# Final residual add moved from the Vector engine to an accumulating DMA over pre-stored output rows

A Trainium2 kernel in raw Bass, reviewed for correctness before it was run.

## The reference

~~~python
import numpy as np
import jax
import jax.numpy as jnp
def _softmax(x, axis=-1):
    return jax.nn.softmax(x, axis=axis)
def _gelu(x):
    return jax.nn.gelu(x, approximate=True)
def _silu(x):
    return jax.nn.silu(x)
def _sigmoid(x):
    return jax.nn.sigmoid(x)
def _layernorm(x, axis=-1, eps=1e-05):
    m = jnp.mean(x, axis=axis, keepdims=True)
    v = jnp.var(x, axis=axis, keepdims=True)
    return (x - m) / jnp.sqrt(v + eps)
def _scatter_add(tgt, idx, src, axis=0):
    return tgt.at[idx].add(src)
def _segment_sum(src, seg, n):
    return jax.ops.segment_sum(src, seg, n)
kernel_name = 'mk_gnn_ffn_d1_gnn_r32_e99859'
def setup_inputs(seed: int=0):
    np.random.seed(seed)
    _w = jnp.asarray
    def _rec_inputs():
        import jax
        import jax.numpy as jnp
        _gk = jax.random.key(seed)
        x = -0.0002117 + 1 * jax.random.normal(jax.random.fold_in(_gk, 1), (10000, 512), jnp.float32)
        _s = jax.random.randint(jax.random.fold_in(_gk, 2), (5000,), 0, 10000, jnp.int32)
        _d = jax.random.randint(jax.random.fold_in(_gk, 3), (5000,), 0, 10000, jnp.int32)
        _loop = jnp.arange(10000, dtype=jnp.int32)
        src = jnp.concatenate([_s, _d, _loop])
        dst = jnp.concatenate([_d, _s, _loop])
        _o = jnp.argsort(dst, stable=True)
        src = src[_o]
        dst = dst[_o]
        return (x, src, dst)
    x, src, dst = _rec_inputs()
    def _L0_gnn_setup():
        import jax, jax.numpy as jnp
        import numpy as np
        N_NODES = 50000
        N_EDGES = 25000
        IN_C = 512
        HID_C = 512
        def _sage_layer(x, src, dst, Wl, bl, Wr, a):
            n = x.shape[0]
            msg = x[src]
            agg = jax.ops.segment_sum(msg, dst, num_segments=n)
            deg = jax.ops.segment_sum(jnp.ones((src.shape[0],), x.dtype), dst, num_segments=n)
            agg = agg / jnp.maximum(deg, 1.0)[:, None]
            out = agg @ Wl + bl + x @ Wr
            return jnp.where(out >= 0, out, a * out)
        key = jax.random.key(seed)
        ks = jax.random.split(key, 16)
        x = jax.random.normal(ks[0], (N_NODES, IN_C), dtype=jnp.float32)
        edge_index = jax.random.randint(ks[1], (2, N_EDGES), 0, N_NODES, dtype=jnp.int64)
        inp = {'x': x, 'edge_index': edge_index}
        dims = [(IN_C, HID_C), (HID_C, HID_C), (HID_C, HID_C)]
        for i, (ci, co) in enumerate(dims):
            s = 1.0 / np.sqrt(ci)
            inp[f'Wl{i}'] = jax.random.uniform(ks[2 + 4 * i], (ci, co), jnp.float32, -s, s)
            inp[f'bl{i}'] = jax.random.uniform(ks[3 + 4 * i], (co,), jnp.float32, -s, s)
            inp[f'Wr{i}'] = jax.random.uniform(ks[4 + 4 * i], (ci, co), jnp.float32, -s, s)
            inp[f'a{i}'] = jnp.full((co,), 0.25, dtype=jnp.float32)
        return inp
    _L0_gnn_all = _L0_gnn_setup()
    _L0_gnn_in = {k: v for k, v in _L0_gnn_all.items() if k in ('Wl0', 'bl0', 'Wr0', 'a0', 'Wl1', 'bl1', 'Wr1', 'a1', 'Wl2', 'bl2', 'Wr2', 'a2')}
    del _L0_gnn_all
    def _L0_ffn_setup():
        import jax, jax.numpy as jnp
        import numpy as np
        B, T, D, F, E, K = (8, 1024, 512, 64, 8, 2)
        def _moe_forward(x, Wr, br, W1, b1, W2, b2):
            Bx, Tx, Dx = x.shape
            xf = x.reshape(-1, Dx)
            logits = xf @ Wr + br
            probs = jax.nn.softmax(logits, axis=-1)
            vals, idx = jax.lax.top_k(probs, K)
            cw = (jax.nn.one_hot(idx, E, dtype=x.dtype) * vals[..., None]).sum(axis=1)
            def body(acc, params):
                W1e, b1e, W2e, b2e, cwe = params
                h = jax.nn.relu(xf @ W1e + b1e)
                y = h @ W2e + b2e
                return (acc + cwe[:, None] * y, None)
            out, _ = jax.lax.scan(body, jnp.zeros_like(xf), (W1, b1, W2, b2, cw.T))
            return out.reshape(Bx, Tx, Dx)
        key = jax.random.key(seed)
        k0, k1, k2, k3 = jax.random.split(key, 4)
        s_d = 1.0 / np.sqrt(D)
        s_f = 1.0 / np.sqrt(F)
        return {'x': jax.random.normal(k0, (B, T, D), jnp.float32), 'Wr': jax.random.uniform(k1, (D, E), jnp.float32, -s_d, s_d), 'br': jnp.zeros((E,), jnp.float32), 'W1': jax.random.uniform(k2, (E, D, F), jnp.float32, -s_d, s_d), 'b1': jnp.zeros((E, F), jnp.float32), 'W2': jax.random.uniform(k3, (E, F, D), jnp.float32, -s_f, s_f), 'b2': jnp.zeros((E, D), jnp.float32)}
    _L0_ffn_all = _L0_ffn_setup()
    _L0_ffn_in = {k: v for k, v in _L0_ffn_all.items() if k in ('Wr', 'br', 'W1', 'b1', 'W2', 'b2')}
    del _L0_ffn_all
    return {'x': x, 'src': src, 'dst': dst, 'L0_gnn_Wl0': _L0_gnn_in['Wl0'], 'L0_gnn_bl0': _L0_gnn_in['bl0'], 'L0_gnn_Wr0': _L0_gnn_in['Wr0'], 'L0_gnn_a0': _L0_gnn_in['a0'], 'L0_gnn_Wl1': _L0_gnn_in['Wl1'], 'L0_gnn_bl1': _L0_gnn_in['bl1'], 'L0_gnn_Wr1': _L0_gnn_in['Wr1'], 'L0_gnn_a1': _L0_gnn_in['a1'], 'L0_gnn_Wl2': _L0_gnn_in['Wl2'], 'L0_gnn_bl2': _L0_gnn_in['bl2'], 'L0_gnn_Wr2': _L0_gnn_in['Wr2'], 'L0_gnn_a2': _L0_gnn_in['a2'], 'L0_ffn_Wr': _L0_ffn_in['Wr'], 'L0_ffn_br': _L0_ffn_in['br'], 'L0_ffn_W1': _L0_ffn_in['W1'], 'L0_ffn_b1': _L0_ffn_in['b1'], 'L0_ffn_W2': _L0_ffn_in['W2'], 'L0_ffn_b2': _L0_ffn_in['b2']}
def reference(x, src, dst, L0_gnn_Wl0, L0_gnn_bl0, L0_gnn_Wr0, L0_gnn_a0, L0_gnn_Wl1, L0_gnn_bl1, L0_gnn_Wr1, L0_gnn_a1, L0_gnn_Wl2, L0_gnn_bl2, L0_gnn_Wr2, L0_gnn_a2, L0_ffn_Wr, L0_ffn_br, L0_ffn_W1, L0_ffn_b1, L0_ffn_W2, L0_ffn_b2):
    import jax
    import jax.numpy as jnp
    def _L0_gnn_ref(x, edge_index, Wl0, bl0, Wr0, a0, Wl1, bl1, Wr1, a1, Wl2, bl2, Wr2, a2):
        import jax, jax.numpy as jnp
        import numpy as np
        N_NODES = 50000
        N_EDGES = 25000
        IN_C = 512
        HID_C = 512
        def _sage_layer(x, src, dst, Wl, bl, Wr, a):
            n = x.shape[0]
            msg = x[src]
            agg = jax.ops.segment_sum(msg, dst, num_segments=n)
            deg = jax.ops.segment_sum(jnp.ones((src.shape[0],), x.dtype), dst, num_segments=n)
            agg = agg / jnp.maximum(deg, 1.0)[:, None]
            out = agg @ Wl + bl + x @ Wr
            return jnp.where(out >= 0, out, a * out)
        src, dst = (edge_index[0], edge_index[1])
        x = _sage_layer(x, src, dst, Wl0, bl0, Wr0, a0)
        x = _sage_layer(x, src, dst, Wl1, bl1, Wr1, a1)
        x = _sage_layer(x, src, dst, Wl2, bl2, Wr2, a2)
        return x
    def _L0_ffn_ref(x, Wr, br, W1, b1, W2, b2):
        import jax, jax.numpy as jnp
        import numpy as np
        B, T, D, F, E, K = (8, 1024, 512, 64, 8, 2)
        def _moe_forward(x, Wr, br, W1, b1, W2, b2):
            Bx, Tx, Dx = x.shape
            xf = x.reshape(-1, Dx)
            logits = xf @ Wr + br
            probs = jax.nn.softmax(logits, axis=-1)
            vals, idx = jax.lax.top_k(probs, K)
            cw = (jax.nn.one_hot(idx, E, dtype=x.dtype) * vals[..., None]).sum(axis=1)
            def body(acc, params):
                W1e, b1e, W2e, b2e, cwe = params
                h = jax.nn.relu(xf @ W1e + b1e)
                y = h @ W2e + b2e
                return (acc + cwe[:, None] * y, None)
            out, _ = jax.lax.scan(body, jnp.zeros_like(xf), (W1, b1, W2, b2, cw.T))
            return out.reshape(Bx, Tx, Dx)
        return _moe_forward(x, Wr, br, W1, b1, W2, b2)
    edge_index = jnp.stack([src, dst])
    x = x + _L0_gnn_ref(_layernorm(x, axis=-1), edge_index, L0_gnn_Wl0, L0_gnn_bl0, L0_gnn_Wr0, L0_gnn_a0, L0_gnn_Wl1, L0_gnn_bl1, L0_gnn_Wr1, L0_gnn_a1, L0_gnn_Wl2, L0_gnn_bl2, L0_gnn_Wr2, L0_gnn_a2)
    x = x + _L0_ffn_ref(_layernorm(x, axis=-1)[None], L0_ffn_Wr, L0_ffn_br, L0_ffn_W1, L0_ffn_b1, L0_ffn_W2, L0_ffn_b2)[0]
    return x
_drawn_inputs = setup_inputs
def setup_inputs(seed=0):
    import zlib
    import numpy as np
    out = dict(_drawn_inputs(seed))
    spreads = {'L0_gnn_a0': (0.25, 0.6),
     'L0_gnn_a1': (0.25, 0.6),
     'L0_gnn_a2': (0.25, 0.6),
     'L0_ffn_br': (0.0, 0.1),
     'L0_ffn_b1': (0.0, 0.635),
     'L0_ffn_b2': (0.0, 0.1)}
    factors = {'L0_gnn_bl0': 7.775, 'L0_gnn_bl1': 4.666, 'L0_gnn_bl2': 2.689}
    for name, (base, spread) in spreads.items():
        noise = np.random.default_rng([zlib.crc32(name.encode()), seed]).standard_normal(out[name].shape)
        drawn = base * np.exp(spread * noise) if base else spread * noise
        out[name] = jnp.asarray(drawn.astype(out[name].dtype))
    for name, factor in factors.items():
        out[name] = (out[name] * factor).astype(out[name].dtype)
    return out
~~~

## The kernel before

This version passed the check below.

Parts that the change does not touch are left out, as marked.

~~~python
from contextlib import ExitStack
import concourse.bass as bass
from concourse import mybir
ALU = mybir.AluOpType
ACT = mybir.ActivationFunctionType
AX = mybir.AxisListType
F32 = mybir.dt.float32
F32R = mybir.dt.float32r
BF16 = mybir.dt.bfloat16
I32 = mybir.dt.int32
U32 = mybir.dt.uint32
P = 128
EPS = 1e-5
FAR = 1 << 22
STEP = 2.0 ** 12
UNDER = 1.0 - 2.0 ** -13
FIRST, LATE = 3, 9
RING = 8
AWAY = 26
def at(i, c, ring):
    return i * ring + c, c % ring, i + c // ring
def build(nc, x, src, dst, Wl, bl, Wr, al, Wg, bg, W1, b1, W2, b2, out):
    N, D = x.shape
    E = src.shape[0]
    X = W1.shape[0]
    F = W1.shape[2]
    C = D // P
    LAYERS = len(Wl)
    NT = -(-N // P)
    ET = -(-E // P)
    ER = E - (ET - 1) * P
    NR = N - (NT - 1) * P
    PAIRS = NT // 2
    assert D == 512 and X * F == 512 and X == 8 and NT == 2 * PAIRS + 1 and ET == 4 * PAIRS + 1
    EB = ET - P
    ZERO = ET * P
    BLOCKS = [(0, P), (1, EB)]
    def uses(slot):
        return PAIRS + (slot == 0)
    y_d = nc.dram_tensor("y_rows", (NT * P, D), F32, kind="Internal").ap()
    s_d = nc.dram_tensor("sum_rows", (ET * P + 1, D), F32, kind="Internal").ap()
    z_d = nc.dram_tensor("z_rows", (AWAY * P, D), F32, kind="Internal").ap()
    b2_d = nc.dram_tensor("b2_rows", (4 * X, D), F32, kind="Internal").ap()
    with ExitStack() as ctx:
        def sb(name, shape, dt=F32):
            return ctx.enter_context(nc.sbuf_tensor(name, shape, dt))
        def pb(name, shape, dt=F32):
            return ctx.enter_context(nc.psum_tensor(name, shape, dt))
        def sem(name):
            return ctx.enter_context(nc.semaphore(name))
# ... lines 51 to 53 left out
        res = sb("res", [P, NT, D])
        wz_at = nc.sbuf_base
        wz = sb("wz", [P, C, D])
        rows_at = nc.sbuf_base
# ... lines 58 to 80 left out
        LG, EX, TOP, CW, HIGH, LOW = (X * k for k in (0, 1, 2, 3, 4, 6))
        STAT, MEAN, VAR, RSTD, SHIFT, LOWEST, SUM, INV, IDX, TOPW = 0, 6, 7, 8, 9, 10, 11, 12, 13, 15
        op = sb("op", [P, 2, 8])
        LO, HI, DST, START, HEAD, BEGUN, NEXT, PREV = range(8)
# ... lines 85 to 88 left out
        cwT = nc.alloc_sbuf_tensor_at("cwT", [P, 2, P], F32R, offset=lists_at)
        highs = nc.alloc_sbuf_tensor_at("highs", [P, 4, D], F32R, offset=hw_at)
        up_raw = nc.alloc_sbuf_tensor_at("up_raw", [P, C, D], F32, offset=res_at)
        up_high = nc.alloc_sbuf_tensor_at("up_high", [P, C, D], F32R, offset=res_at)
        up_low = nc.alloc_sbuf_tensor_at("up_low", [P, C, D], F32R, offset=res_at + 16 * D)
        up_cross = nc.alloc_sbuf_tensor_at("up_cross", [P, C, D], F32R, offset=res_at + 32 * D)
        wg2 = nc.alloc_sbuf_tensor_at("wg2", [P, C, 2 * X], F32R, offset=res_at + 48 * D)
        twos = nc.alloc_sbuf_tensor_at("twos", [P, P], F32R, offset=res_at + 48 * D + 4 * P)
        b1s = nc.alloc_sbuf_tensor_at("b1s", [P, D], F32R, offset=res_at + 52 * D)
        b1raw, b1high = res[:, 24, :], res[:, 25, :]
        two_rows = res[:, 12, 2 * P:2 * P + 1]
        down_raw = nc.alloc_sbuf_tensor_at("down_raw", [P, C, D], F32, offset=res_at + 56 * D)
        down_high = nc.alloc_sbuf_tensor_at("down_high", [P, C, D], F32R, offset=res_at + 56 * D)
        down_low = nc.alloc_sbuf_tensor_at("down_low", [P, C, D], F32R, offset=res_at + 72 * D)
        down_cross = nc.alloc_sbuf_tensor_at("down_cross", [P, C, D], F32R, offset=res_at + 88 * D)
        h_high = nc.alloc_sbuf_tensor_at("h_high", [P, D], F32R, offset=wz_at)
        h_low = nc.alloc_sbuf_tensor_at("h_low", [P, D], F32R, offset=wz_at + 4 * D)
        h_cross = nc.alloc_sbuf_tensor_at("h_cross", [P, D], F32R, offset=wz_at + 8 * D)
        xhs = nc.alloc_sbuf_tensor_at("xhs", [P, 2, D], F32R, offset=wy_at)
        xls = nc.alloc_sbuf_tensor_at("xls", [P, 2, D], F32R, offset=wy_at + 8 * D)
        xcs = nc.alloc_sbuf_tensor_at("xcs", [P, 2, D], F32R, offset=hw_at)
        b2s = nc.alloc_sbuf_tensor_at("b2s", [P, D], F32R, offset=hw_at + 8 * D)
        avec = nc.alloc_sbuf_tensor_at("avec", [P, D], F32, offset=hw_at + 12 * D)
        wy = nc.alloc_sbuf_tensor_at("wy", [P, C, D], F32, offset=wy_at)
        w_high = nc.alloc_sbuf_tensor_at("w_high", [P, C, D], F32R, offset=wy_at)
        w_low = nc.alloc_sbuf_tensor_at("w_low", [P, C, D], F32R, offset=wz_at)
        w_part = nc.alloc_sbuf_tensor_at("w_part", [P, C, D], F32R, offset=outs_at)
        w_cross = nc.alloc_sbuf_tensor_at("w_cross", [P, C, D], F32R, offset=hw_at)
        x_high = nc.alloc_sbuf_tensor_at("x_high", [P, D], F32R, offset=hTs_at)
        x_low = nc.alloc_sbuf_tensor_at("x_low", [P, D], F32R, offset=bvec_at)
        x_cross = nc.alloc_sbuf_tensor_at("x_cross", [P, 2, D], F32R, offset=outs_at + 8 * D)
        lows = nc.alloc_sbuf_tensor_at("lows", [P, RING, D], F32R, offset=rows_at)
        sel = nc.alloc_sbuf_tensor_at("sel", [P, 4, P], F32R, offset=hTs_at)
        lower, ones, first = (hTs[:, 0, k, :] for k in range(3))
        onehot = hTs1.bitcast(BF16).rearrange("p (g n) -> p g n", g=4)
        mendM = hTs1[:, 0:2 * ET].rearrange("p (b t) -> p b t", b=2)
        openlo = [hTs1[:, 320:320 + P], outs[:, 3, 320:320 + P]]
# ... lines 126 to 145 left out
        psS = [pb(f"psS{s}", [P, D]) for s in range(2)]
        psH = pb("psH", [P, D])
        psM = pb("psM", [P, D])
        def psZ(l, s):
            return (psY[s] if l == 0 else (psH, psM)[s])[:, :]
        ids_pad = sem("ids_pad")
        ids_in = sem("ids_in")
# ... lines 153 to 194 left out
        y_st = sems("y_st", 2)
        var_in = sems("var_in", 2)
        rstd_in = sems("rstd_in", 2)
        shift_in = sems("shift_in", 2)
# ... lines 199 to 220 left out
        cw_sb = sems("cw_sb", 2)
        hT_ps = sems("hT_ps", 2)
        o_ps = sems("o_ps", 2)
        o_sb = sems("o_sb", 2)
        o_st = sems("o_st", 2)
        z_st = sem("z_st")
        z_back = sem("z_back")
        ex_in = sem("ex_in")
        ex_set = sem("ex_set")
        hid_high = sem("hid_high")
        hid_low = sem("hid_low")
        hid_cross = sem("hid_cross")
        down_ps = sem("down_ps")
        down_wide = sem("down_wide")
        top_set = sem("top_set")
        gchain = sem("gchain")
        cw_made = sem("cw_made")
        pad_set = sem("pad_set")
        block = ctx.enter_context(nc.Block())
        def all_turns(eng, signals, rounds, step=1):
            for slot, s in enumerate(signals):
                eng.wait_ge(s, rounds * uses(slot) * step)
        def turns(eng, n, fresh):
            if fresh:
                yield 0
            with eng.Fori(1 if fresh else 0, n) as i:
                yield i
        def each_pair(eng, step, fresh):
            for i in turns(eng, PAIRS, fresh):
                for c in range(2):
                    step(i, c)
            step(PAIRS, 0)
        def span(eng, first, last):
            if eng is nc.tensor:
                yield from range(first, last)
            else:
                with eng.Fori(first, last) as i:
                    yield i
# ... lines 259 to 283 left out
        START_SLOT = (1, 0)
        MEND_SLOT = (2, 3)
        def stored(eng, b, l):
            for g in range(4):
                n = P // 4 if b == 0 else uses(g)
                eng.wait_ge(seg_st[g], 16 * (l * uses(g) + n))
        def two_on(edges):
            return [(i, c + 2) for i, c in edges if not (isinstance(i, int) and 4 * i + c + 2 >= ET)]
        def rows_of(t, n=P):
            return slice(t * P, t * P + n) if isinstance(t, int) else bass.ds(t * P, n)
        def kept(t, n=P):
            return res[0:n, t, :] if isinstance(t, int) else res[0:n, bass.ds(t, 1), :].rearrange("p a d -> p (a d)")
        def part(t, c):
            if isinstance(t, int):
                return res[:, t, c * P:(c + 1) * P]
            return res[:, bass.ds(t, 1), c * P:(c + 1) * P].rearrange("p a n -> p (a n)")
        def col(table, t):
            return table[:, t:t + 1] if isinstance(t, int) else table[:, bass.ds(t, 1)]
        def node_of(k):
            return k + AWAY if k < NT - AWAY else k - (NT - AWAY)
        def place(k):
            return k + AWAY if k < NT - AWAY else k - (NT - AWAY) + AWAY
        def load_x(eng, i, c, ring, read, rounds, signal):
            t, s, n = at(i, c, 2)
            eng.wait_ge(read[s], rounds * uses(s) + n)
            r = NR if isinstance(t, int) and t == NT - 1 else P
            eng.dma_start(ring[0:r, s, :], x[rows_of(t, r)]).then_inc(signal[s], 16)
        @block.sync
        def _(sp):
# ... lines 313 to 316 left out
            def store_y(i, c, k):
                t, s, n = at(i, c, 2)
                sp.wait_ge(y_sb[s], k * uses(s) + n + 1)
                sp.dma_start(y_d[rows_of(t)], outs[:, s, :]).then_inc(y_st[s], 16)
            sp.wait_ge(ids_pad, 2)
            for name, v in (("src", src), ("dst", dst)):
# ... lines 323 to 341 left out
            sp.dma_start(b2_d, b2s[0:4 * X, :].bitcast(F32)).then_inc(b2_st, 16)
            def load_own(k):
                t, s, n = node_of(k), k % 2, k // 2
                sp.wait_ge(var_in[s], uses(s) + n)
                r = NR if t == NT - 1 else P
                sp.dma_start(outs[0:r, s, :], x[rows_of(t, r)]).then_inc(xe_in[s], 16)
            def make_room():
                for a in range(0, AWAY, 2):
# ... lines 350 to 359 left out
            for l in range(LAYERS):
# ... lines 361 to 366 left out
                        sp.wait_ge(seg_ps[START_SLOT[b]], (l + 1) * uses(START_SLOT[b]))
                    sp.dma_start(rows[0:r, START_SLOT[b], :], starts_d[b * P:b * P + r]).then_inc(mend_in[b], 16)
                for g in range(4):
                    sp.wait_ge(seg_ps[g], (l + 1) * uses(g))
                if l + 1 < LAYERS:
                    load_w(wy, Wl[l + 1], wy_in)
                else:
                    load_row(avec, al[l], avec_in)
                    sp.wait_ge(b2_st, 16)
                    sp.wait_ge(pad_set, 2)
                    sp.dma_start(b2s[0:4 * X, :].bitcast(F32), b2_d).then_inc(b2_back, 16)
                if l + 1 == LAYERS:
                    sp.wait_ge(mend_st, 32 * LAYERS)
                    for k in range(4):
                        load_own(k)
                all_turns(sp, z_sb, l + 1)
                if l + 1 < LAYERS:
                    each_pair(sp, lambda i, c: store_y(i, c, l + 1), True)
            def store_out(k):
                t, s, n = node_of(k), k % 2, k // 2
                r = NR if t == NT - 1 else P
                sp.wait_ge(o_sb[s], n + 1)
                sp.dma_start(out[rows_of(t, r)], kept(place(k), r)).then_inc(o_st[s], 16)
            def bring_back(j):
                for s in range(2):
                    sp.wait_ge(o_st[s], 16 * (j + 1))
                a = 2 * j
                sp.dma_start(res[:, AWAY + a:AWAY + a + 2, :], z_d[a * P:(a + 2) * P].rearrange("(t p) d -> p t d", p=P))\
                  .then_inc(z_back, 16)
            for k in range(4, NT):
                load_own(k)
                if k >= 6:
                    store_out(k - 6)
                j = k - AWAY - 4
                if 0 <= j < AWAY // 2:
                    bring_back(j)
            for k in range(NT - 6, NT):
                store_out(k)
            all_turns(sp, o_st, 1, 16)
            sp.wait_ge(zero_st, 16)
        @block.gpsimd
        def _(pool):
            pool.memset(int_rows("src", 1), 0).then_inc(ids_pad, 1)
            pool.memset(int_rows("dst", 1), -1).then_inc(ids_pad, 1)
            load_x(pool, 0, 0, rows, xn_ready, 0, x_in)
            load_x(pool, 0, 1, rows, xn_ready, 0, x_in)
            pool.iota(iota[:, :], pattern=[[1, P]], base=0, channel_multiplier=0,
                      allow_small_or_imprecise_dtypes=True).then_inc(const_set, 1)
            pool.memset(ident[:, :], 0.0).then_inc(const_set, 1)
            pool.memset(hTs0[:, 0:2 * P], 1.0).then_inc(const_set, 1)
            pool.memset(hTs0[:, 2 * P:3 * P], 0.0).then_inc(const_set, 1)
            pool.memset(zeros[0:1, :], 0.0).then_inc(zero_set, 1)
            pool.wait_ge(const_set, 4)
            pool.affine_select(out=ident[:, :], in_=ident[:, :], compare_op=ALU.not_equal, fill=1.0, base=0,
                               pattern=[[-1, P]], channel_multiplier=1).then_inc(const_set, 1)
            pool.affine_select(out=lower, in_=lower, compare_op=ALU.is_gt, fill=0.0, base=0,
# ... lines 423 to 430 left out
            def rstd(i, c, k):
                t, s, n = at(i, c, 2)
                pool.wait_ge(var_in[s], k * uses(s) + n + 1)
                pool.tensor_tensor(st[:, s, RSTD:RSTD + 1], st[:, s, VAR:VAR + 1], half, ALU.pow)\
                    .then_inc(rstd_in[s], 1)
# ... lines 436 to 450 left out
            def gather_node(i, c, l, read=xn_ready):
                t, s, n = at(i, c, 2)
                pool.wait_ge(read[s], (uses(s) if read is var_in else (l + 1) * uses(s)) + n)
                pool.indirect_dma_start(out=rows[:, s, :], out_offset=None, in_=s_d,
                                        in_offset=bass.IndirectOffsetOnAxis(ap=col(nodeI, t), axis=0),
                                        bounds_check=ZERO).then_inc(node_in[s], 16)
            for l in range(LAYERS):
# ... lines 458 to 465 left out
                for b, r in BLOCKS:
                    stored(pool, b, l)
                    g = MEND_SLOT[b]
                    pool.wait_ge(seg_ps[g], (l + 1) * uses(g))
                    last = P * P - 1 if b == 0 else ZERO
                    pool.indirect_dma_start(out=rows[0:r, g, :], out_offset=None, in_=s_d[0:last + 1],
                                            in_offset=bass.IndirectOffsetOnAxis(ap=ixf[0:r, b:b + 1], axis=0),
# ... lines 473 to 489 left out
            def gather_own(k, read, rounds):
                s, n = k % 2, k // 2
                pool.wait_ge(read[s], rounds * uses(s) + n)
                pool.indirect_dma_start(out=rows[:, s, :], out_offset=None, in_=s_d,
                                        in_offset=bass.IndirectOffsetOnAxis(ap=col(nodeI, node_of(k)), axis=0),
                                        bounds_check=ZERO).then_inc(node_in[s], 16)
            def scale_shift(k):
# ... lines 497 to 501 left out
            def gates(k):
                s, n = k % 2, k // 2
                def gate(a):
                    return sm[:, s, a:a + X]
                pool.wait_ge(top_set, k + 1)
                for a, j in ((LG, 0), (EX, 1)):
                    pool.tensor_scalar(gate(a), iota[:, 0:X], st[:, s, IDX + j:IDX + j + 1], st[:, s, TOPW + j:TOPW + j + 1],
                                       ALU.is_equal, ALU.mult).then_inc(gchain, 1)
                pool.wait_ge(hg_sb[s], n)
                pool.wait_ge(cw_set[s], n)
                pool.wait_ge(gchain, 2 * (k + 1))
                pool.tensor_tensor(gate(CW), gate(LG), gate(EX), ALU.add).then_inc(cw_made, 1)
            gather_own(0, xn_ready, LAYERS)
            gather_own(1, xn_ready, LAYERS)
            scale_shift(0)
            gather_own(2, var_in, 1)
            scale_shift(1)
            gather_own(3, var_in, 1)
            for k in range(NT):
                gates(k)
                if k + 2 < NT:
                    scale_shift(k + 2)
                if k + 4 < NT:
                    gather_own(k + 4, var_in, 1)
        @block.tensor
        def _(pe):
            def transposes(dest, tile, signal=None):
                for c in range(C):
                    mm = pe.transpose(dest[:, c * P:(c + 1) * P], tile[:, c * P:(c + 1) * P], ident[:, :])
                if signal is not None:
                    mm.then_inc(signal, 1)
            def turn_lists():
                pe.wait_ge(rows_set, 1)
                for b, r in BLOCKS:
                    for k, name in enumerate(("src", "lo", "hi", "head")):
                        mm = pe.transpose(psS[b][:, k * P:k * P + r], flt_rows(name, b)[0:r, :], ident[0:r, 0:r])
                    mm.then_inc(lists_ps, 1)
            def x_transpose(i, c, k):
                t, s, n = at(i, c, 2)
                pe.wait_ge(xn_ready[s], k * uses(s) + n + 1)
                pe.wait_ge(xT_kept[s], k * uses(s) + n)
                transposes(psT[s], rows[:, 2 + s, :], xT_ps[s])
            def kept_product(dest, t, w, signal):
# ... lines 545 to 575 left out
            def count(i, c, start=False):
                t, g, n = at(i, c, 4)
                pe.wait_ge(oh_set[g], 2 * (n + 1))
                pe.matmul(psH[:, 0:NT], onehot[:, g, 0:P], onehot[:, g, P:P + NT], start=start, stop=True,
                          skip_group_check=True).then_inc(oh_used[g], 1)
            def first_dense():
# ... lines 582 to 619 left out
            def plan_counts():
# ... lines 621 to 624 left out
                for b, r in BLOCKS:
                    mm = pe.transpose(psH[:, (1 + b) * P:(1 + b) * P + r], openlo[b][0:r, :], ident[0:r, 0:r])
                mm.then_inc(plan_ps, 1)
            def plan_heads():
# ... lines 629 to 751 left out
            def down_parts(k):
                s, n = k % 2, k // 2
                if k > 0:
                    pe.wait_ge(o_sb[1 - s], (k - 1) // 2 + 1)
                pe.wait_ge(hid_high, k + 1)
                for q in range(C):
# ... lines 758 to 764 left out
            def down_across(k):
# ... lines 766 to 772 left out
                pe.matmul(psH[:, :], cwT[:, s, :], b2s[:, :], start=False, stop=True, skip_group_check=True)\
                  .then_inc(o_ps[s], 1)
            x_turn(0)
            all_turns(pe, z_sb, LAYERS)
# ... lines 777 to 797 left out
        def _(act):
            def copy(o, i_, signal):
                act.activation(o, i_, ACT.Copy).then_inc(signal, 1)
            def keep_xT(i, c, k):
# ... lines 802 to 816 left out
            def take_y(i, c, k):
                t, s, n = at(i, c, 2)
                act.wait_ge(y_ps[s], k * uses(s) + n + 1)
                act.wait_ge(y_st[s], 16 * (k * uses(s) + n))
                copy(outs[:, s, :], psY[s][:, :], y_sb[s])
            def high(i, c, l):
                t, g, n = at(i, c, 4)
                act.wait_ge(edge_in[t % RING], landed(t, l))
                act.wait_ge(seg_ps[g], l * uses(g) + n)
                copy(highs[:, g, :], rows[:, t % RING, :], hi_set[g])
            def take_sums(i, c, l):
                t, g, n = at(i, c, 4)
                act.wait_ge(seg_ps[g], l * uses(g) + n + 1)
                act.wait_ge(seg_st[g], 16 * (l * uses(g) + n))
                copy(outs[:, g, :], psS[g % 2][:, :], seg_sb[g])
            def load_z(l):
                for q in range(C):
# ... lines 834 to 836 left out
            def store_sums(i, c, l):
                t, g, n = at(i, c, 4)
                act.wait_ge(seg_sb[g], l * uses(g) + n + 1)
                act.dma_start(s_d[rows_of(t)], outs[:, g, :]).then_inc(seg_st[g], 16)
            act.wait_ge(acol_set, 1)
            for l in range(LAYERS):
# ... lines 843 to 847 left out
                if l == 0:
                    for i in turns(act, PAIRS, True):
                        for c in range(2):
                            keep_xT(i, c + 1, 0)
                            take_y(i, c, 0)
                else:
                    keep_xT(0, 1, l)
                    def tile(i, c):
# ... lines 856 to 905 left out
                                        scale=sm[:, s, CW + e:CW + e + 1])
                g_.then_inc(hg_sb[s], 1)
            def norm(k):
                s, n = k % 2, k // 2
                act.wait_ge(shift_in[s], n + 1)
                act.activation(rows[:, 2 + s, :], kept(place(k)), ACT.Identity, scale=st[:, s, RSTD:RSTD + 1],
                               bias=st[:, s, SHIFT:SHIFT + 1]).then_inc(xn_ready[s], 1)
            def h_top(k):
                s, n = k % 2, k // 2
                act.wait_ge(down_ps, k)
                act.wait_ge(hT_ps[s], n + 1)
                act.activation(h_high[:, :], psS[0][:, :], ACT.Copy, scale=UNDER).then_inc(hid_high, 1)
                act.wait_ge(o_ps[s], n)
                act.wait_ge(cw_ps[s], n + 1)
                copy(cwT[0:4 * X, s, :], psS[1][0:4 * X, 0:P], cw_sb[s])
            def widen_down(k):
                act.wait_ge(down_ps, k + 1)
                act.activation(psH[:, :], psH[:, :], ACT.Copy, scale=1.0 + 1.0 / STEP).then_inc(down_wide, 1)
            act.wait_ge(mend_add, 2 * LAYERS)
            act.wait_ge(pad_set, 2)
            norm(0)
            x_top(0)
            for k in range(NT):
                if k >= 2:
                    h_top(k - 2)
                if k + 1 < NT:
                    norm(k + 1)
                if k >= 1:
                    gated(k - 1)
                exps(k)
                up_wide(k)
                if k + 1 < NT:
                    x_top(k + 1)
                if k >= 2:
                    widen_down(k - 2)
            h_top(NT - 2)
            gated(NT - 1)
            widen_down(NT - 2)
            h_top(NT - 1)
            widen_down(NT - 1)
        @block.vector
        def _(dve):
            done = [0]
            def link(ins):
                done[0] += 1
                ins.then_inc(vchain, 1)
                dve.wait_ge(vchain, done[0])
            def linker(tile, per):
                k = [0]
                base = done[0]
                def one(ins):
                    k[0] += 1
                    ins.then_inc(vchain, 1)
                    dve.wait_ge(vchain, tile * per + (base + k[0]))
                    assert k[0] <= per
                return one
            def copy(o, i_):
                return dve.tensor_copy(o, i_)
            def split_dst():
# ... lines 965 to 1006 left out
            def split_b2():
                dve.wait_ge(b2_in, 64)
                link(dve.tensor_scalar(group, group, 3, 1, ALU.arith_shift_right, ALU.bitwise_and))
                link(copy(is_low, group))
                link(dve.tensor_scalar(is_high, is_low, -1.0, 1.0, ALU.mult, ALU.add))
                link(copy(b2high.bitcast(F32R), b2raw))
                link(dve.tensor_tensor(b2raw, b2raw, b2high, ALU.subtract))
                link(dve.tensor_scalar(b2raw, b2raw, is_low, None, ALU.mult))
                dve.scalar_tensor_tensor(b2s[0:4 * X, :], b2high, is_high, b2raw, ALU.mult, ALU.add).then_inc(b2_set, 1)
            def carry(k):
                dve.memset(scrap[:, k:k + 1], 0.0)
# ... lines 1018 to 1023 left out
            def variance(s):
                var = st[:, s, VAR:VAR + 1]
                dve.tensor_scalar(var, var, EPS, None, ALU.add).then_inc(var_in[s], 1)
            def norm_x(i, c, one=None):
                t, s, n = at(i, c, 2)
# ... lines 1029 to 1104 left out
            def take_z(i, c, l):
                t, s, n = at(i, c, 2)
                dve.wait_ge(z_ps[s], l * uses(s) + n + 1)
                dve.tensor_tensor(kept(t), psZ(l, s), bvec[:, :], ALU.add).then_inc(z_sb[s], 1)
            def select(i, c, l):
                t, g, n = at(i, c, 4)
# ... lines 1111 to 1124 left out
            def bend(i, c, k):
                t, s, n = at(i, c, 2)
                dve.wait_ge(neg_set[s], (k - 1) * uses(s) + n + 1)
                dve.scalar_tensor_tensor(kept(t), psT[s][:, :], 0.0, kept(t), ALU.max, ALU.add).then_inc(xT_kept[s], 1)
            def high_x(i, c, k):
                t, s, n = at(i, c, 2)
                dve.wait_ge(xT_kept[s], k * uses(s) + n + 1)
                dve.wait_ge(hh_ps, (k - 1) * NT + t)
                dve.tensor_scalar(x_high[:, :], kept(t), UNDER, None, ALU.mult).then_inc(xh_set, 1)
            def split_x(i, c, k):
                t, s, n = at(i, c, 2)
# ... lines 1136 to 1145 left out
                dve.wait_ge(xd_set[so], (k - 1) * uses(so) + no + 1)
                dve.tensor_tensor(x_low[:, :], kept(t), x_high[:, :].bitcast(F32), ALU.subtract).then_inc(xl_set, 1)
                dve.wait_ge(xl_set, used + 1)
                dve.wait_ge(y_ps[s], k * uses(s) + n)
# ... lines 1150 to 1175 left out
            def split_small():
# ... lines 1177 to 1179 left out
                dve.tensor_tensor(wg2[:, :, X:2 * X], wgs[:, :, :], wg2[:, :, 0:X].bitcast(F32), ALU.subtract)\
                   .then_inc(ex_set, 1)
                link(dve.tensor_tensor(two_rows, ident[:, 0:1], ident[:, 1:2], ALU.add))
                dve.tensor_scalar(twos[:, :], iota[:, :], 0.0, two_rows, ALU.is_ge, ALU.mult).then_inc(ex_set, 1)
                link(copy(b1high.bitcast(F32R), b1raw))
                link(dve.tensor_tensor(b1raw, b1raw, b1high, ALU.subtract))
                link(dve.tensor_scalar(b1raw, b1raw, ident[:, 1:2], None, ALU.mult))
                link(dve.scalar_tensor_tensor(b1s[:, :], b1high, ident[:, 0:1], b1raw, ALU.mult, ALU.add))
                dve.sem_inc(ex_set, 1)
            def split_half(raw, high_, low_, cross_, q, again):
                if not again:
                    link(dve.tensor_scalar(cross_[:, q, :], raw[:, q, :], UNDER, None, ALU.mult))
                    link(dve.tensor_tensor(low_[:, q, :], raw[:, q, :], row(cross_, q), ALU.subtract))
                else:
                    link(dve.tensor_tensor(high_[:, q, :], raw[:, q, :], row(low_, q), ALU.subtract))
                    link(dve.scalar_tensor_tensor(cross_[:, q, :], row(cross_, q), -1.0 / STEP, row(low_, q),
                                                  ALU.mult, ALU.add))
                    link(dve.tensor_scalar(low_[:, q, :], row(low_, q), STEP, None, ALU.mult))
                    dve.sem_inc(ex_set, 1)
            def split_experts(j):
                if j == 0:
                    split_small()
                if j < 2 * C:
                    split_half(up_raw, up_high, up_low, up_cross, j // 2, j % 2)
                else:
                    split_half(down_raw, down_high, down_low, down_cross, j // 2 - C, j % 2)
            def x_parts(k):
# ... lines 1207 to 1212 left out
                dve.scalar_tensor_tensor(xcs[:, s, :], xls[:, s, :].bitcast(F32), -(1.0 + STEP), psT[s][:, :],
                                         ALU.mult, ALU.add).then_inc(xd_set[s], 1)
            def h_parts(k):
                s, n = k % 2, k // 2
                dve.wait_ge(hid_high, k + 1)
                dve.tensor_tensor(h_low[:, :], psS[0][:, :], h_high[:, :].bitcast(F32), ALU.subtract).then_inc(hid_low, 1)
                dve.wait_ge(hid_low, k + 1)
                dve.wait_ge(o_ps[1 - s], (k + 1) // 2)
                dve.scalar_tensor_tensor(h_cross[:, :], h_low[:, :].bitcast(F32), -(1.0 + STEP), psS[0][:, :],
                                         ALU.mult, ALU.add).then_inc(hid_cross, 1)
            def gate_parts(k):
                s, n = k % 2, k // 2
# ... lines 1225 to 1230 left out
            def experts(k, ahead=True, own=True):
                s, n, na = k % 2, k // 2, k // 2 + 1
                if ahead:
                    degree, own_x = col(rdeg, node_of(k + 2)), kept(place(k + 2))
                a, v, q = rows[:, s, :], rows[:, 2 + s, :], outs[:, s, :]
                def stat(k, size=1):
# ... lines 1237 to 1245 left out
                if ahead:
                    if k + 2 == NT - AWAY:
                        dve.wait_ge(z_back, 16 * (AWAY // 2))
                    dve.wait_ge(node_in[s], 16 * ((LAYERS - 1) * uses(s) + na + 1))
                    k_a = step(dve.scalar_tensor_tensor(a, a, degree, own_x, ALU.mult, ALU.add))
                if own:
                    after(k_lg)
                    dve.tensor_reduce(stat(LOWEST), gate(LG), AX.X, ALU.min).then_inc(lg_sb[s], 1)
                if ahead:
# ... lines 1255 to 1257 left out
                    dve.wait_ge(xe_in[s], 16 * (na + 1))
                    k_q = step(dve.scalar_tensor_tensor(q, a, 0.0, q, ALU.max, ALU.add))
                if own:
                    dve.wait_ge(p_sb[s], n + 1)
# ... lines 1262 to 1264 left out
                if ahead:
                    after(k_q)
                    k_x = step(dve.tensor_tensor(own_x, q, v, ALU.add))
                if own:
                    after(k_top)
                    step(dve.tensor_scalar(stat(TOPW, 2), sm[:, s, TOP:TOP + 2], stat(INV), None, ALU.mult))
                    carry(1)
                    k_idx = step(dve.max_index(smi[:, :], gate(TOP), gate(EX)))
                if ahead:
                    after(k_x)
                    carry(2)
                    k_bn = step(dve.bn_stats(stat(STAT, 6), own_x))
                if own:
                    after(k_idx)
                    dve.tensor_copy(stat(IDX, 2), smi[:, 0:2]).then_inc(top_set, 1)
                if ahead:
                    after(k_bn)
                    carry(3)
                    k_var = step(dve.bn_aggr(stat(MEAN, 2), stat(STAT, 6)))
                if ahead:
                    after(k_var)
                    variance(s)
            def finish(k):
                s, n = k % 2, k // 2
                dve.wait_ge(o_ps[s], n + 1)
                dve.tensor_tensor(kept(place(k)), psH[:, :], kept(place(k)), ALU.add).then_inc(o_sb[s], 1)
            def step(ins):
                done[0] += 1
                ins.then_inc(vchain, 1)
                return done[0]
            def after(k):
                dve.wait_ge(vchain, k)
            for l in range(LAYERS):
                if l == 0:
                    make_plan()
                dve.wait_ge(bvec_in, 16 * (l + 1))
                def take_edge(e):
                    select(*e, l)
                    low(*e, l)
                take_z(0, 0, l)
                take_z(0, 1, l)
                take_edge((0, 0))
                take_edge((0, 1))
                for t in range(2, FIRST):
# ... lines 1309 to 1319 left out
                for b, r in BLOCKS:
                    g = MEND_SLOT[b]
                    dve.wait_ge(mend_g[b], 16 * (l + 1))
                    dve.wait_ge(mend_ps, 2 * l + b + 1)
                    dve.tensor_tensor(rows[0:r, g, :], rows[0:r, g, :], psS[b][0:r, :], ALU.add)\
                       .then_inc(mend_add, 1)
                if l + 1 < LAYERS:
# ... lines 1327 to 1332 left out
                if l + 1 < LAYERS:
# ... lines 1334 to 1336 left out
                    bend(0, 0, l + 1)
                    high_x(0, 0, l + 1)
                    take_z(*late[-2], l)
                    next_x(0, 2, l + 1)
                    bend(0, 1, l + 1)
                    split_low(l)
                    take_z(*late[-1], l)
                else:
                    dve.wait_ge(avec_in, 16)
                    for k in range(2):
                        experts(k - 2, own=False)
                    for node in late[-3:]:
                        take_z(*node, l)
                all_turns(dve, z_sb, l + 1)
                if l + 1 < LAYERS:
                    each_split(dve, lambda i, c: split_x(i, c, l + 1))
            x_parts(0)
            for k in range(NT):
                if k >= 3:
                    finish(k - 3)
                if k >= 2:
                    h_parts(k - 2)
                if k >= 1:
                    gate_parts(k - 1)
                experts(k, ahead=(k + 2 < NT))
                if k + 1 < NT:
                    x_parts(k + 1)
            finish(NT - 3)
            h_parts(NT - 2)
            gate_parts(NT - 1)
            finish(NT - 2)
            h_parts(NT - 1)
            finish(NT - 1)
_INS = ["x", "src", "dst"] + [f"L0_gnn_{k}{l}" for l in range(3) for k in ("Wl", "bl", "Wr", "a")] \
    + [f"L0_ffn_{k}" for k in ("Wr", "br", "W1", "b1", "W2", "b2")]
def kernel(**inputs):
    import numpy as _np
    import concourse.bacc as _bacc
    from concourse import mybir as _mybir
    from concourse.bass_utils import run_bass_kernel_spmd as _run
    nc = _bacc.Bacc("TRN2", target_bir_lowering=False, num_devices=1)
    arrays, aps = {}, {}
    for name in _INS:
        a = _np.ascontiguousarray(inputs[name])
        arrays[f"in_{name}"] = a
        aps[name] = nc.dram_tensor(f"in_{name}", a.shape, _mybir.dt.from_np(a.dtype), kind="ExternalInput").ap()
    out = nc.dram_tensor("out_rows", inputs["x"].shape, F32, kind="ExternalOutput").ap()
    gnn = {k: [aps[f"L0_gnn_{k}{l}"] for l in range(3)] for k in ("Wl", "bl", "Wr", "a")}
    build(nc, aps["x"], aps["src"], aps["dst"], gnn["Wl"], gnn["bl"], gnn["Wr"], gnn["a"],
          *(aps[f"L0_ffn_{k}"] for k in ("Wr", "br", "W1", "b1", "W2", "b2")), out)
    r = _run(nc, [arrays], core_ids=[0])
    return r.results[0]["out_rows"]
~~~

## The change

The last step of each 128-row block added the expert result in `psH` to the kept residual on the Vector engine and then stored the sum. Now sync stores the residual rows to `out` as soon as they are final. The Scalar engine copies `psH` into a small SBUF buffer `added`, and GpSimd adds that buffer onto the same output rows with an accumulating DMA. This takes one full-width pass per block off the Vector engine while keeping the same fp32 sum.

~~~diff
--- before.py
+++ after.py
@@ -103,8 +103,9 @@
         down_cross = nc.alloc_sbuf_tensor_at("down_cross", [P, C, D], F32R, offset=res_at + 88 * D)
         h_high = nc.alloc_sbuf_tensor_at("h_high", [P, D], F32R, offset=wz_at)
         h_low = nc.alloc_sbuf_tensor_at("h_low", [P, D], F32R, offset=wz_at + 4 * D)
         h_cross = nc.alloc_sbuf_tensor_at("h_cross", [P, D], F32R, offset=wz_at + 8 * D)
+        added = nc.alloc_sbuf_tensor_at("added", [P, D], F32, offset=wz_at + 12 * D)
         xhs = nc.alloc_sbuf_tensor_at("xhs", [P, 2, D], F32R, offset=wy_at)
         xls = nc.alloc_sbuf_tensor_at("xls", [P, 2, D], F32R, offset=wy_at + 8 * D)
         xcs = nc.alloc_sbuf_tensor_at("xcs", [P, 2, D], F32R, offset=hw_at)
         b2s = nc.alloc_sbuf_tensor_at("b2s", [P, D], F32R, offset=hw_at + 8 * D)
@@ -235,8 +236,9 @@
         top_set = sem("top_set")
         gchain = sem("gchain")
         cw_made = sem("cw_made")
         pad_set = sem("pad_set")
+        base_st = sem("base_st")
         block = ctx.enter_context(nc.Block())
         def all_turns(eng, signals, rounds, step=1):
             for slot, s in enumerate(signals):
                 eng.wait_ge(s, rounds * uses(slot) * step)
@@ -381,28 +383,26 @@
                         load_own(k)
                 all_turns(sp, z_sb, l + 1)
                 if l + 1 < LAYERS:
                     each_pair(sp, lambda i, c: store_y(i, c, l + 1), True)
-            def store_out(k):
+            def store_base(k):
                 t, s, n = node_of(k), k % 2, k // 2
                 r = NR if t == NT - 1 else P
-                sp.wait_ge(o_sb[s], n + 1)
-                sp.dma_start(out[rows_of(t, r)], kept(place(k), r)).then_inc(o_st[s], 16)
+                sp.wait_ge(var_in[s], uses(s) + n + 1)
+                sp.dma_start(out[rows_of(t, r)], kept(place(k), r)).then_inc(base_st, 16)
             def bring_back(j):
                 for s in range(2):
                     sp.wait_ge(o_st[s], 16 * (j + 1))
                 a = 2 * j
                 sp.dma_start(res[:, AWAY + a:AWAY + a + 2, :], z_d[a * P:(a + 2) * P].rearrange("(t p) d -> p t d", p=P))\
                   .then_inc(z_back, 16)
-            for k in range(4, NT):
-                load_own(k)
-                if k >= 6:
-                    store_out(k - 6)
+            for k in range(NT):
+                if k + 4 < NT:
+                    load_own(k + 4)
+                store_base(k)
                 j = k - AWAY - 4
                 if 0 <= j < AWAY // 2:
                     bring_back(j)
-            for k in range(NT - 6, NT):
-                store_out(k)
             all_turns(sp, o_st, 1, 16)
             sp.wait_ge(zero_st, 16)
         @block.gpsimd
         def _(pool):
@@ -516,14 +516,24 @@
             scale_shift(0)
             gather_own(2, var_in, 1)
             scale_shift(1)
             gather_own(3, var_in, 1)
+            def add_out(k):
+                t, s, n = node_of(k), k % 2, k // 2
+                r = NR if t == NT - 1 else P
+                pool.wait_ge(o_sb[s], n + 1)
+                pool.wait_ge(base_st, 16 * NT if k + 3 >= NT else 16 * (k + 3))
+                pool.dma_start(out[rows_of(t, r)], added[0:r, :], accum_op=ALU.add).then_inc(o_st[s], 16)
             for k in range(NT):
                 gates(k)
                 if k + 2 < NT:
                     scale_shift(k + 2)
                 if k + 4 < NT:
                     gather_own(k + 4, var_in, 1)
+                if k >= 3:
+                    add_out(k - 3)
+            for k in range(NT - 3, NT):
+                add_out(k)
         @block.tensor
         def _(pe):
             def transposes(dest, tile, signal=None):
                 for c in range(C):
@@ -920,13 +930,20 @@
                 copy(cwT[0:4 * X, s, :], psS[1][0:4 * X, 0:P], cw_sb[s])
             def widen_down(k):
                 act.wait_ge(down_ps, k + 1)
                 act.activation(psH[:, :], psH[:, :], ACT.Copy, scale=1.0 + 1.0 / STEP).then_inc(down_wide, 1)
+            def take_out(k):
+                s, n = k % 2, k // 2
+                act.wait_ge(o_ps[s], n + 1)
+                act.wait_ge(o_st[1 - s], 16 * ((k + 1) // 2))
+                copy(added[:, :], psH[:, :], o_sb[s])
             act.wait_ge(mend_add, 2 * LAYERS)
             act.wait_ge(pad_set, 2)
             norm(0)
             x_top(0)
             for k in range(NT):
+                if k >= 3:
+                    take_out(k - 3)
                 if k >= 2:
                     h_top(k - 2)
                 if k + 1 < NT:
                     norm(k + 1)
@@ -937,13 +954,16 @@
                 if k + 1 < NT:
                     x_top(k + 1)
                 if k >= 2:
                     widen_down(k - 2)
+            take_out(NT - 3)
             h_top(NT - 2)
             gated(NT - 1)
             widen_down(NT - 2)
             h_top(NT - 1)
+            take_out(NT - 2)
             widen_down(NT - 1)
+            take_out(NT - 1)
         @block.vector
         def _(dve):
             done = [0]
             def link(ins):
@@ -1283,12 +1303,8 @@
                     k_var = step(dve.bn_aggr(stat(MEAN, 2), stat(STAT, 6)))
                 if ahead:
                     after(k_var)
                     variance(s)
-            def finish(k):
-                s, n = k % 2, k // 2
-                dve.wait_ge(o_ps[s], n + 1)
-                dve.tensor_tensor(kept(place(k)), psH[:, :], kept(place(k)), ALU.add).then_inc(o_sb[s], 1)
             def step(ins):
                 done[0] += 1
                 ins.then_inc(vchain, 1)
                 return done[0]
@@ -1351,23 +1367,18 @@
                 if l + 1 < LAYERS:
                     each_split(dve, lambda i, c: split_x(i, c, l + 1))
             x_parts(0)
             for k in range(NT):
-                if k >= 3:
-                    finish(k - 3)
                 if k >= 2:
                     h_parts(k - 2)
                 if k >= 1:
                     gate_parts(k - 1)
                 experts(k, ahead=(k + 2 < NT))
                 if k + 1 < NT:
                     x_parts(k + 1)
-            finish(NT - 3)
             h_parts(NT - 2)
             gate_parts(NT - 1)
-            finish(NT - 2)
             h_parts(NT - 1)
-            finish(NT - 1)
 _INS = ["x", "src", "dst"] + [f"L0_gnn_{k}{l}" for l in range(3) for k in ("Wl", "bl", "Wr", "a")] \
     + [f"L0_ffn_{k}" for k in ("Wr", "br", "W1", "b1", "W2", "b2")]
 def kernel(**inputs):
     import numpy as _np
~~~

## The check

The check is the build for the chip, then a run in the instruction-level simulator with its race detector on. The run must end, and the outputs must be finite and agree with the reference within bounds. The ways it can end:

A. it passes
B. a data race: two accesses to the same memory (SBUF, PSUM or DRAM) that nothing orders, a PSUM bank conflict among them
C. a semaphore race: a wait that different increments can meet, or an increment or clear that is not ordered with a wait and can change what the wait sees
D. deadlock or hang: instructions wait on each other for ever, whether the build finds the cycle, the simulator stops, or the run times out
E. NaN or inf turns up in an output or on the way
F. wrong values: finite, but they differ from the reference by more than the check allows
G. a read of memory that was never written or still holds another tile's data, or an access out of bounds
H. the build refuses the kernel: no space, an operand or instruction that the hardware rules do not allow, or a check of the builder such as low-precision accumulation
I. the chip stops the program with an error

## The review, before the run

Here NT = 79, PAIRS = 39, AWAY = 26, and the slot uses are 40 and 39.

**`out` rows.** `store_base(k)` writes them and `add_out(k)` reads and rewrites them. The order comes from `pool.wait_ge(base_st, 16 * NT if k + 3 >= NT else 16 * (k + 3))`. This place deserves the least trust.
- All 79 stores share one semaphore, so the question is how many can be in flight at that wait.
- `store_base(m)` sits behind `load_own(m + 4)`, which needs the variance of block m+2.
- Before `add_out(k)`, GpSimd passes `scale_shift(k + 5)`, so variance k+5 should exist. Store k+3 may therefore already be issued.
- Variance k+6 needs `take_out(k + 1)`, which needs `add_out(k)` to finish. The issued stores are thus 0..k+3.
- If a late store could overtake an early one, 16·(k+3) could be met with one of the stores up to k+2 still out. The Trainium skill ("DMA: Bandwidth & Descriptors") says completion is not FIFO per issuing engine, so 16·(k+4) would be the strict count.
- The version that passed already did the same on `o_st`. `bring_back(0)` waited for 16 on each slot after 25 stores had been issued from sync. The detector accepted that, so it evidently takes one queue's increments in order. Then 16·(k+3) means stores 0..k+2 have landed, two more than needed.

**`added`.** The Scalar engine writes it and the accumulating DMA reads it. `act.wait_ge(o_st[1 - s], 16 * ((k + 1) // 2))` is exactly the completion of `add_out(k - 1)`, so one buffer suffices and each `o_st` has one DMA in flight. The bytes are the fourth quarter of `wz`, after `h_high`, `h_low` and `h_cross`. The z products that read `wz` precede `o_ps(0)` on the PE. `w_low` also spans all of `wz`, but its products come before the last layer's z products on the PE. Some allocations are not shown, so another alias is possible but unlikely.

**`psH`.** The reader is now ACT, and the PE still waits for `o_sb` of k−1 in `down_parts`. `widen_down(k-2)` follows `take_out(k-3)` on ACT, in the tail too. No bank is shared in time.

**Waits lost with `finish`.**
- `h_parts` keeps its own `o_ps` wait before it writes `h_cross`.
- `h_low` is written before that wait. `hid_high(k)` follows `down_ps >= k`, and the names and the Karatsuba form put the low product in `down_parts`.
- In the loop, `take_out(k-3)` also precedes `h_top(k-2)`. Only the last block relies on `down_ps` alone.

**Residual slots.** `store_base` waits `uses(s) + n + 1` on `var_in`, after `own_x` is final, and nothing modifies the slot afterwards. `bring_back(j)` overwrites the slots of blocks 2j and 2j+1. It waits for both adds, which follow both base stores and both `norm` reads. The last `bring_back` is at k = 42, before `experts(51)` asks for `z_back`.

**Deadlock.**
- `take_out(k-3)` needs `add_out(k-4)`, in GpSimd trip k−1 after `experts(k-1)`. That needs only ACT work of trip k−1.
- `add_out(0)` needs stores 0..2, hence variance 4, which exists before GpSimd gets there.
- For k ≥ 76 the wait is 16·79, and all 79 stores depend only on variances and, through `bring_back`, on adds 0 to 25.
- The tail order `h_top(NT-1)`, `take_out(NT-2)`, `widen_down(NT-1)` closes.
- The PE loop is hidden. It would have to place work needing ACT trip k before `down_across(k-3)` to lock.

**Counts.** `all_turns(sp, o_st, 1, 16)` expects 640 and 624, matching 40 and 39 adds.

**Shapes and rules.** Block 52 is node 78 with 16 rows, and both DMAs use the same r. Accumulation is issued from GpSimd, as the same skill page requires; there is no cast. The rows are 2 KiB of fp32. Every accumulated byte was written first, so no NaN is read.

**Numerics.** It is one fp32 add of the same two numbers.

Chances: A 66%, B 9%, C 11%, D 5%, E 1%, F 2%, G 2%, H 3%, I 1%.

Forecast: A

## The result

The version failed with a semaphore race.

~~~text
SemaphoreRace: Pool (I-3432) waits for semaphore $253 base_st >= 48, which can be met by SP (I-338) (incremented it to 32), SP (I-342) (incremented it to 48) and also by SP (I-342) (incremented it to 48), SP (I-346) (incremented it to 64): on hardware the wait may pass after either.
~~~

## The repair

A later version passed the same check. Against the failing version:

~~~diff
--- before.py
+++ after.py
@@ -231,19 +231,19 @@
         hid_high = sem("hid_high")
         hid_low = sem("hid_low")
         hid_cross = sem("hid_cross")
         down_ps = sem("down_ps")
         down_wide = sem("down_wide")
         top_set = sem("top_set")
         gchain = sem("gchain")
         cw_made = sem("cw_made")
         pad_set = sem("pad_set")
-        base_st = sem("base_st")
+        base_st = sems("base_st", 2)
         block = ctx.enter_context(nc.Block())
         def all_turns(eng, signals, rounds, step=1):
             for slot, s in enumerate(signals):
                 eng.wait_ge(s, rounds * uses(slot) * step)
         def turns(eng, n, fresh):
             if fresh:
                 yield 0
             with eng.Fori(1 if fresh else 0, n) as i:
                 yield i
@@ -382,19 +382,20 @@
                     for k in range(4):
                         load_own(k)
                 all_turns(sp, z_sb, l + 1)
                 if l + 1 < LAYERS:
                     each_pair(sp, lambda i, c: store_y(i, c, l + 1), True)
             def store_base(k):
                 t, s, n = node_of(k), k % 2, k // 2
                 r = NR if t == NT - 1 else P
                 sp.wait_ge(var_in[s], uses(s) + n + 1)
-                sp.dma_start(out[rows_of(t, r)], kept(place(k), r)).then_inc(base_st, 16)
+                sp.wait_ge(base_st[s], 16 * n)
+                sp.dma_start(out[rows_of(t, r)], kept(place(k), r)).then_inc(base_st[s], 16)
             def bring_back(j):
                 for s in range(2):
                     sp.wait_ge(o_st[s], 16 * (j + 1))
                 a = 2 * j
                 sp.dma_start(res[:, AWAY + a:AWAY + a + 2, :], z_d[a * P:(a + 2) * P].rearrange("(t p) d -> p t d", p=P))\
                   .then_inc(z_back, 16)
             for k in range(NT):
                 if k + 4 < NT:
                     load_own(k + 4)
@@ -515,19 +516,19 @@
             gather_own(1, xn_ready, LAYERS)
             scale_shift(0)
             gather_own(2, var_in, 1)
             scale_shift(1)
             gather_own(3, var_in, 1)
             def add_out(k):
                 t, s, n = node_of(k), k % 2, k // 2
                 r = NR if t == NT - 1 else P
                 pool.wait_ge(o_sb[s], n + 1)
-                pool.wait_ge(base_st, 16 * NT if k + 3 >= NT else 16 * (k + 3))
+                pool.wait_ge(base_st[s], 16 * (n + 1))
                 pool.dma_start(out[rows_of(t, r)], added[0:r, :], accum_op=ALU.add).then_inc(o_st[s], 16)
             for k in range(NT):
                 gates(k)
                 if k + 2 < NT:
                     scale_shift(k + 2)
                 if k + 4 < NT:
                     gather_own(k + 4, var_in, 1)
                 if k >= 3:
                     add_out(k - 3)
~~~

## Why

**The lines.** All 79 residual stores count on one semaphore: `sp.dma_start(out[rows_of(t, r)], kept(place(k), r)).then_inc(base_st, 16)`. `store_base` itself waits only on `var_in`, not on an earlier store. GpSimd then reads progress from the total with `pool.wait_ge(base_st, 16 * NT if k + 3 >= NT else 16 * (k + 3))`. This treats a total of 48 as "stores 0, 1 and 2 have landed". Nothing in the code makes it so.

**The count in the message.** NT is 79, so 48 = 16·(k+3) holds only for k = 0. The failing wait is the one in `add_out(0)`, reached in GpSimd's trip k = 3.

In that trip, `gather_own(7, var_in, 1)` comes before `add_out(0)` and waits for `var_in[1] >= 39 + 3`, the variance of block 5. On sync, `store_base(3)` follows `load_own(7)`, which waits for the same value. Store 3 can therefore already be in flight when GpSimd stands at its wait, and the full total is 64, not 48.

The message fits. I-338, I-342 and I-346 are four apart, and one sync trip issues four instructions: a wait and a DMA in `load_own`, then a wait and a DMA in `store_base`. They raise the total to 32, 48 and 64, which makes them stores 1, 2 and 3. The tool holds that 48 can be met through stores 1 and 2, or through 2 and 3. In the second case store 1 may still be outstanding; the two increments of a pair make only 32, so the third 16 is that of store 0, which is in neither pair.

The same pattern repeats later. As long as each store sits behind a `load_own`, the issued stores are at most 0..k+3, as the review worked out, and the wait asks for 16·(k+3) of 16·(k+4). The last `load_own` is in sync's trip 74; stores 75 to 78 wait for their own variances alone, so by `add_out(72)` stores 0..77 can be issued, and the wait asks for 16·75 of 16·78. Only the waits with k ≥ 76 ask for every increment.

**The repair.** All its changed lines concern `base_st`.
- `base_st = sems("base_st", 2)` gives each block parity its own counter.
- `sp.wait_ge(base_st[s], 16 * n)` holds a store back until every earlier store of that parity has landed. Only one store per semaphore is then in flight.
- `pool.wait_ge(base_st[s], 16 * (n + 1))` can then be met only by the first n+1 stores of that parity, the last of which is store k.

This is a cure, because the condition now means what the accumulate needs. The split alone would not have been enough: at `add_out(74)`, after the last `load_own`, stores 74, 76 and 78 could all be in flight on slot 0, and the last 16 of the count could come from any of them (not run). The issue guard on a single semaphore should also work, but would allow one store in flight instead of two (not run).

**Not settled.** The evidence does not show how the tool chooses the pairs it prints. It also does not show why the earlier version's `bring_back`, which waited for 16 on each `o_st` after many stores from sync, was accepted. A threshold of 16·(k+4), capped at 16·NT, would still be too low for k = 71 to 74, where more than k+4 stores can be issued (not run).

## On a chip

Yes, it could do harm. The Trainium skill ("DMA: Bandwidth & Descriptors") says that completions on one issuing engine's queue are not first-in first-out, that early increments of later DMAs sharing a semaphore can fill its count, and that a plain write landing inside an accumulate's read and write is lost; it reports stale partitions measured in one program with a shared semaphore. If one DMA engine lags about three stores behind the others, its rows of block 74 or 75, which no later `load_own` follows, can be stored during or after the add, so some of that block's output comes out wrong with no error; no chip run is shown.

## The review in hindsight

The review named the cause and chose another letter. It singled out this wait, counted the issued stores as 0..k+3 (right until the `load_own` calls end, too few for k = 71 to 74), quoted the rule that completion is not FIFO per issuing engine, and gave 16·(k+4) as "the strict count". It still put C at 11%.

The step that went wrong is "The detector accepted that, so it evidently takes one queue's increments in order." One accepted wait was turned into a rule about the tool. That wait is a different one: `bring_back` waits on sync, the engine that issued the stores, while `add_out` waits on GpSimd. Whether that difference explains the acceptance is not shown, but it was enough to make the precedent unsafe.

The code answered the question without any precedent. `store_base` has no wait on `base_st`, so four stores can have been issued, with stores 1, 2 and 3 still in flight, when a total of three is asked for, and the line "stores 0..k+2 have landed, two more than needed" does not follow.

## What to carry to other kernels

When a wait on a shared DMA semaphore stands for one particular transfer, count how many transfers on it may have been issued by then. If that is more than the threshold covers, nothing held the later ones back until the earlier ones had landed, and nothing had already shown the waiting engine that the counted ones had landed, different increments can meet the wait, even with one issuing queue; a margin of two extra stores did not help here. Keep one transfer in flight per semaphore, by a semaphore per slot together with a wait before the next issue. Do not infer from another wait that passed that the checker orders a queue's completions.
